# A change to a kernel

A Trainium2 kernel in raw Bass for eight cores. Each change is traced through the code before it is run; then its result is given, and at the end why.

## The inputs

From the reference program:

~~~python
kernel_name = 'mk_decoder_preln_d1_seqx_r8_e34ec3'
~~~

The reference program's inputs, by name, type and shape, before any split over the cores:

~~~text
x: float32 [16, 128, 256]
ctx_512: float32 [16, 128, 64]
L0_attn_W_qkv: float32 [256, 3072]
L0_attn_W_out: float32 [2048, 256]
L0_attn_s: float32 [1, 8, 4]
L0_xattn_Wq: float32 [2048, 256]
L0_xattn_w_kc_q: float32 [16, 128, 192]
L0_xattn_w_kc_kv: float32 [16, 128, 64]
L0_xattn_W_qr: float32 [16, 192, 64]
L0_xattn_W_kr: float32 [16, 64, 64]
L0_xattn_Wo: float32 [256, 2048]
L0_ffn_router_w: float32 [8, 256]
L0_ffn_norm_w: float32 [256]
L0_ffn_gate_w: float32 [8, 256, 128]
L0_ffn_up_w: float32 [8, 256, 128]
L0_ffn_down_w: float32 [8, 128, 256]
~~~

## The kernel

This version passes the check below. Parts that the changes do not touch are left out, as marked.

~~~python
import numpy as np
import concourse.bass as bass
from concourse import mybir
from contextlib import ExitStack
F32 = mybir.dt.float32
F32R = mybir.dt.float32r
I32 = mybir.dt.int32
ALU = mybir.AluOpType
ACT = mybir.ActivationFunctionType
AX = mybir.AxisListType
NCORES = 8
BATCHES = 16
NB = BATCHES // NCORES
P = 128
D = 256
DC = D // P
HD = 64
LN_EPS = 1e-5
RMS_EPS = 1e-6
MASKED = -3.0e38
SU, CU = 4, 2
SELF = NB * SU
UNITS = SELF + NB * CU
NSTAGE = 6
ROOT_MAGIC = 0x5f3759df
ALSO_TIMES = [HD ** -0.5, -1.0, 0.5]
RSTEPS = 8
WARM = (0, 0)
PROJ = ["k", "q0", "q1", "q2", "q3", "v"]
ROPED = ["k", "q0", "q1", "q2", "q3"]
NPROJ, NROPE = len(PROJ), len(ROPED)
ROPE_BUF = {"k": 0, "q0": 1, "q1": 2, "q2": 0, "q3": 2}
ROPE_BEFORE = {"k": 3 - NROPE, "q0": 1 - NROPE, "q1": 4 - NROPE, "q2": 0, "q3": 2}
SPLIT_OUT, SPLIT_FFN, NSPLIT = 6, 10, 16
EXPERT_ORDER = [4, 5, 0, 1, 2, 3]
OUT_STEP = {1: 0, 2: 1, 3: 2, 4: 3}
EXPERT_STEP = {5: [0], 6: [1], 7: [2], 8: [3], 10: [4, 5]}
def self_inputs(n):
    b, u = divmod(n, SU)
    own = lambda *what: [(b, w) for w in what]
    next_ = lambda *what: [(b + 1, w) for w in what if b + 1 < NB]
    if n >= SELF:
        return [], [], []
    return [(own("q2", "q3") if b == 0 else own("q2"), own("q2"), own("q1")),
            (own("v") if b == 0 else own("q3", "v"), own("q3"), own("q2")),
            (next_("k", "q0"), next_("k", "q0"), own("q3")),
            (next_("q1"), next_("q1"), next_("k", "q0"))][u]
TURNS = [("ln", 0), ("k", 0), ("q0", 0)]
BANKS = [("proj", 0, s) for s in range(3)]
MID = {3: [("b", 0)], 5: [("at", 1)], 6: [("a", 1)], 7: [("a", 3)], 8: [("n", 0)], 9: [("n", 2)]}
EARLY = {5: [("a", 0)], 6: [("at", 3)]}
LATE = {1: [("g", 0)], 2: [("g", 1)], 3: [("b", 1)], 4: [("at", 0)], 5: [("at", 2)], 6: [("a", 2)],
        7: [("cq", 0), ("cq", 1)], 8: [("n", 1)]}
for _n in range(10):
    _made, _, _turned = self_inputs(_n)
    _qk = [(_w, _b) for _b, _w in _turned] + ([("ln", 1)] if _n == 1 else [])
    _weights = [("p0", _n - 2), ("p1", _n - 2)] if _n >= 2 else []
    TURNS += _weights + _qk if _n == 3 else _qk + _weights
    TURNS += {5: [("kv", 0)], 7: [("ln", 2)], 8: [("kv", 1)]}.get(_n, [])
    _banks = [("proj", _b, PROJ.index(_w)) for _b, _w in _made]
    BANKS += _banks[:1] + MID.get(_n, []) + EARLY.get(_n, []) + _banks[1:] + LATE.get(_n, [])
TURNS += [("p0", 8), ("p1", 8), ("ln", 3), ("p0", 9), ("p1", 9), ("p0", 10), ("p1", 10), ("p0", 11), ("p1", 11),
          ("h", 0), ("h", 1), ("h", 2), ("h", 3)]
BANKS += [("n", 3), ("cq", 3), ("gate", 0), ("up", 0), ("gate", 2), ("up", 2)]
def decoder_layer(nc, x, ctx, wqkv, wout, sink, wqr_t, wkr_t, wkcq_t, wq, wkckv, wo_t, router, norm_w,
                  experts, ident, mask, rope, rope_c, tri, out):
    with ExitStack() as stack:
        def sb(name, shape, dt=F32):
            return stack.enter_context(nc.sbuf_tensor(name, shape, dt))
        def sem(name):
            return stack.enter_context(nc.semaphore(name))
        def bank(name):
            return stack.enter_context(nc.psum_tensor(name, [P, 512], F32))
        def over(name, shape, dt, host, skip):
            return nc.alloc_sbuf_tensor_at(name, shape, dt, offset=nc.lookup_mloc(host).addr + skip)
        stage = [sb(f"stage{i}", [P, 1024]) for i in range(NSTAGE)]
        big_w = [sb(f"big_w_{x}", [P, 6144], F32R) for x in ("hi", "lo")]
        wqkv_sb = [w[:].rearrange("p (s c n) -> p s c n", s=NPROJ, c=DC) for w in big_w]
        gate_sb = [w[:, 0:2048].rearrange("p (c n) -> p c n", c=DC) for w in big_w]
        up_sb = [w[:, 2048:4096].rearrange("p (c n) -> p c n", c=DC) for w in big_w]
        down_sb = [w[:, 4096:6144].rearrange("p (e n) -> p e n", e=8) for w in big_w]
        wout_sb = [sb(f"wout_{x}", [P, 16, D], F32R) for x in ("hi", "lo")]
        wqr_sb = sb("wqr_sb", [96, 2, 16, HD])
        wkr_sb = sb("wkr_sb", [P, 8, 2 * HD])
        wkckv_sb = over("wkckv_sb", [P, 16, HD], F32, "wkr_sb", 0)
        wkcq_sb = sb("wkcq_sb", [96, 2, 16, P])
        wo_sb = over("wo_sb", [P, 16, D], F32, "wkcq_sb", 0)
        wq_sb = over("wq_sb", [P, 16, D], F32, "big_w_lo", 0)
        fold_g = [sb(f"fold_g{v}", [P, 512]) for v in range(2)]
        fold_at = [over(f"fold_at{i}", [P, 512], F32, f"fold_g{i}", 0) for i in range(2)]
        fold_a = over("fold_a", [P, DC, 8, P], F32, "wqr_sb", 0)
        fold_n = [over(f"fold_n_{x}", [P, 8, D], F32R, f"wout_{x}", 0) for x in ("hi", "lo")]
        ident_sb = sb("ident_sb", [P, P])
        mask_sb = sb("mask_sb", [P, P])
        no_mask = sb("no_mask", [P, P])
        sink_sb = sb("sink_sb", [P, 32])
        rope_sb = sb("rope_sb", [P, 2, 2, 16])
        rope_c_sb = sb("rope_c_sb", [P, 2, HD])
# ... lines 99 to 103 left out
        X = sb("X", [P, NB, D])
# ... lines 105 to 156 left out
        w_hi, qkv_lo, wout_lo, expert_lo = [sem(f"w_{x}") for x in ("hi", "qkv_lo", "wout_lo", "expert_lo")]
        x_added, stats, norm_step, scale_ready = [sem(x) for x in ("x_added", "stats", "norm_step", "scale_ready")]
        xn_ready, ln_turned, xn_t_hi, xn_t_ready = sem("xn_ready"), sem("ln_turned"), sem("xn_t_hi"), sem("xn_t_ready")
        projected, v_out = sem("projected"), sem("v_out")
        plain_out, rot_done, roped_done, qk_turned = sem("plain_out"), sem("rot_done"), sem("roped_done"), sem("qk_turned")
        k_ready, q_ready = sem("k_ready"), sem("q_ready")
        zeroed = sem("zeroed")
# ... lines 164 to 167 left out
        pv_done, o_hi, o_ready, o_used = sem("pv_done"), sem("o_hi"), sem("o_ready"), sem("o_used")
        g_done, g_out, b_done, b_out = sem("fold_g_done"), sem("fold_g_out"), sem("fold_b_done"), sem("fold_b_out")
        at_done, at_out = sem("fold_at_done"), sem("fold_at_out")
        a_done, a_out = sem("fold_a_done"), sem("fold_a_out")
        n_done, n_hi, n_out = sem("fold_n_done"), sem("fold_n_hi"), sem("fold_n_out")
        kv_part, kv_copied, kv_turned, kv_ready = [sem(f"kv_{x}") for x in ("part", "copied", "turned", "ready")]
# ... lines 174 to 181 left out
        def flat(t):
            return t[:].rearrange("p a b -> p (a b)")
        def landing(k):
            return stage[k % NSTAGE][:], (ld_stage[k % NSTAGE], 16 * (k // NSTAGE + 1))
        def split_place(k):
            if SPLIT_OUT <= k < SPLIT_FFN:
                return [flat(w)[:, (k - SPLIT_OUT) * 1024:(k - SPLIT_OUT + 1) * 1024] for w in wout_sb]
            k = k if k < SPLIT_OUT else EXPERT_ORDER[k - SPLIT_FFN]
            return [w[:, k * 1024:(k + 1) * 1024] for w in big_w]
        def split_lo(k):
            if k < SPLIT_OUT:
                return qkv_lo, k + 1
            return (wout_lo, k - SPLIT_OUT + 1) if k < SPLIT_FFN else (expert_lo, k - SPLIT_FFN + 1)
        def turn_bank(*item):
            return turn_ps[TURNS.index(item) % 2]
        def proj_bank(*item):
            return proj_ps[BANKS.index(item) % 2]
        def wait_turn_bank(pe, *item):
            i = TURNS.index(item) - 2
            if i < 0:
                return
            kind, which = TURNS[i]
            if kind == "ln":
                pe.wait_ge(xn_t_ready, which + 1)
            elif kind == "k":
                pe.wait_ge(k_ready, which + 1)
            elif kind[0] == "q":
                pe.wait_ge(q_ready, SU * which + int(kind[1]) + 1)
            elif kind == "p0":
                pe.wait_ge(p_t0_ready, which + 1)
            elif kind == "p1":
                pe.wait_ge(p_t1_ready, which + 1)
            elif kind == "kv":
                pe.wait_ge(kv_ready, which + 1)
            else:
                pe.wait_ge(h_t_ready, which + 1)
        def wait_proj_bank(pe, *item):
            i = BANKS.index(item) - 2
            if i < 0:
                return
            kind, which = BANKS[i][0], BANKS[i][-1]
            if kind == "proj" and PROJ[which] == "v":
                pe.wait_ge(v_out, BANKS[i][1] + 1)
            elif kind == "proj":
                pe.wait_ge(rot_done, NROPE * BANKS[i][1] + which + 1)
            else:
                free = {"g": g_out, "b": b_out, "at": at_out, "a": a_out, "n": n_out, "cq": cq_ready,
                        "gate": silu_ready, "up": up_read}[kind]
                pe.wait_ge(free, which + 1)
        def hidden_there(i):
            return (hidden_first, i + 1) if i < 2 else (hidden_ready, i - 1)
        def gate_bank(i):
            return proj_bank("gate", i) if i % 2 == 0 else score_ps[0]
        def up_bank(i):
            return proj_bank("up", i) if i % 2 == 0 else score_ps[1]
        def latent_query_bank(i):
            return score_ps[0] if i == CU else proj_bank("cq", i)
        def proj_scale(b, what):
            return ln_also[0][:, b:b + 1] if what[0] == "q" else ln_rs[0][:, b, 0:1]
        def norm_bank(k):
            return turn_bank("ln", k)[:, 0:D] if k < 2 * NB else y_ps[:, D:2 * D]
        def queries_of(n):
            return q_t[n % 2]
        def last_of_batch(n):
            return n in (SU - 1, SELF - 1, SELF + CU - 1, UNITS - 1)
        def first_of_batch(n):
            return n == 0 or last_of_batch(n - 1)
        def scaled_here(part, b):
            return part == 1 and b == 0
        def halves_of(n):
            return 2 if n >= UNITS - CU else 1
        def parts_done(n, half):
            return n + 1 if halves_of(n) == 1 else UNITS - CU + 2 * (n - UNITS + CU) + half + 1
        def heads_in(n, half):
            return slice(0, 8) if halves_of(n) == 1 else slice(4 * half, 4 * half + 4)
        def batch_of(n):
            return n // SU if n < SELF else (n - SELF) // CU
        def nothing():
            pass
        block = stack.enter_context(nc.Block())
        @block.sync
        def _(sp):
            def load_chunk(k, src):
                if k >= NSTAGE:
                    sp.wait_ge(*split_lo(k - NSTAGE))
                    if k - NSTAGE < NPROJ:
                        sp.wait_ge(projected, k - NSTAGE + 1)
                place, (loaded, _) = landing(k)
                sp.dma_start(place, src).then_inc(loaded, 16)
            def load_expert(i):
                load_chunk(SPLIT_FFN + i, experts[:, EXPERT_ORDER[i]])
# ... lines 273 to 279 left out
            load_chunk(2, wqkv[:, 2])
            for k in range(3, NPROJ):
                load_chunk(k, wqkv[:, k])
            sp.dma_start(wqr_sb[:], wqr_t).then_inc(ld_wqr, 16)
# ... lines 284 to 290 left out
            for k in range(3):
                load_chunk(SPLIT_OUT + k, wout[:, k])
            sp.wait_ge(projected, NPROJ + PROJ.index("q0") + 1)
            sp.dma_start(wq_sb[:, 0:8], wq[:, 0:8]).then_inc(ld_wq[0], 16)
            load_chunk(SPLIT_OUT + 3, wout[:, 3])
            sp.wait_ge(g_done, 2)
            sp.dma_start(wo_sb[:], wo_t).then_inc(ld_wo, 16)
            load_expert(0)
            sp.wait_ge(projected, NPROJ + PROJ.index("q2") + 1)
            sp.dma_start(wq_sb[:, 8:16], wq[:, 8:16]).then_inc(ld_wq[1], 16)
            load_expert(1)
# ... lines 302 to 310 left out
        def _(pe):
            def turn(dst, src):
                return nc.tensor.transpose(dst, src, ident_sb[:])
# ... lines 314 to 327 left out
            def turn_norm(k):
                pe.wait_ge(xn_ready, k + 1)
                if k < 2 * NB:
                    wait_turn_bank(pe, "ln", k)
                else:
                    pe.wait_ge(x_added, k - NB + 1)
                ps = norm_bank(k)
                for c in range(DC):
                    last = turn(ps[:, c * P:(c + 1) * P], xn[k % 2][:, c * P:(c + 1) * P])
                last.then_inc(ln_turned, 1)
            def project(b, what):
                seq = PROJ.index(what)
                wait_proj_bank(pe, "proj", b, seq)
                if b == 0:
                    pe.wait_ge(xn_t_ready, 1)
                    place, loaded = landing(seq)
                    pe.wait_ge(*loaded)
                    chunk = place.rearrange("p (c n) -> p c n", c=DC)
                    for c in range(DC):
                        last = nc.tensor.matmul(proj_bank("proj", b, seq)[:], xn_whole[:, c, :], chunk[:, c, :],
                                                start=c == 0, stop=c == DC - 1)
                    last.then_inc(projected, 1)
                    return
                if seq == 0:
                    pe.wait_ge(xn_t_hi, b)
                pe.wait_ge(w_hi, seq + 1)
                accumulate(proj_bank("proj", b, seq)[:],
                           [([t[:, c, :] for t in xn_t[b]], [w[:, seq, c, :] for w in wqkv_sb]) for c in range(DC)],
                           True, True, (xn_t_ready, b + 1), right_lo=split_lo(seq)).then_inc(projected, 1)
            def turn_qk(b, what):
                pe.wait_ge(roped_done, b * NROPE + ROPED.index(what) + 1)
                wait_turn_bank(pe, what, b)
                ps = turn_bank(what, b)
                src = roped[ROPE_BUF[what]][:].rearrange("p a b c -> p (a b c)")
                for m in range(4):
                    last = turn(ps[:, m * P:(m + 1) * P], src[:, m * P:(m + 1) * P])
                last.then_inc(qk_turned, 1)
# ... lines 365 to 429 left out
            def head(i, j):
                return 8 * (i // 4) + 4 * j + i % 4
# ... lines 432 to 443 left out
            def fold_keys(v):
                wait_proj_bank(pe, "b", v)
                pe.wait_ge(g_out, v + 1)
                pe.wait_ge(ld_wkr, 16)
                for m in range(4):
                    last = nc.tensor.matmul(proj_bank("b", v)[:, m * P:(m + 1) * P], fold_g[v][:, m * P:(m + 1) * P],
                                            wkr_sb[:, 4 * v + m, :], start=True, stop=True)
                last.then_inc(b_done, 1)
            def fold_inputs(t):
                wait_proj_bank(pe, "at", t)
                pe.wait_ge(b_out, t // 2 + 1)
                pe.wait_ge(ld_wq[t // 2], 16)
                for i in range(2):
                    for j in range(2):
                        cols = slice(((2 * t + i) % 4) * P + j * HD, ((2 * t + i) % 4) * P + (j + 1) * HD)
                        last = nc.tensor.matmul(proj_bank("at", t)[j * HD:(j + 1) * HD, i * D:(i + 1) * D],
                                                fold_b[t // 2][:, cols], wq_sb[:, head(2 * t + i, j), :],
                                                start=True, stop=True)
                last.then_inc(at_done, 1)
            def turn_inputs(t):
                wait_proj_bank(pe, "a", t)
                pe.wait_ge(at_out, t + 1)
                for c in range(DC):
                    for i in range(2):
                        last = turn(proj_bank("a", t)[:, (2 * c + i) * P:(2 * c + i + 1) * P],
                                    fold_at[t % 2][:, i * D + c * P:i * D + (c + 1) * P])
                last.then_inc(a_done, 1)
# ... lines 471 to 495 left out
            def turn_latents(b):
                pe.wait_ge(kv_copied, 1)
                wait_turn_bank(pe, "kv", b)
                turn(turn_bank("kv", b)[:, 0:P], latents[:, b].rearrange("p a d -> p (a d)")).then_inc(kv_turned, 1)
            fill = {"g": fold_queries, "b": fold_keys, "at": fold_inputs, "a": turn_inputs, "n": fold_outputs,
                    "cq": latent_queries}
            def logits(b):
                pe.wait_ge(xn_t_ready, 2 * NB + b + 1)
                pe.wait_ge(rw_ready, 4)
                accumulate(y_ps[:, 0:8],
                           [([t[:, c, :] for t in xn_t[b]], [w[:, c, :] for w in router_w]) for c in range(DC)],
                           True, True, (xn_t_ready, 2 * NB + b + 1)).then_inc(logit_done, 1)
# ... lines 508 to 534 left out
            def turn_hidden(b, half):
                i = 2 * b + half
                pe.wait_ge(*hidden_there(i))
                wait_turn_bank(pe, "h", i)
                for e in range(4):
                    last = turn(turn_bank("h", i)[:, e * P:(e + 1) * P], hidden[half][:, e * P:(e + 1) * P])
                last.then_inc(h_turned, 1)
# ... lines 542 to 552 left out
            def keep_busy(count):
                for _ in range(count):
                    nc.tensor.matmul(y_ps[:, 0:P], no_mask[:], no_mask[:], start=True, stop=True)
# ... lines 556 to 562 left out
            turn_qk(0, "k")
            project(0, "q1")
            turn_qk(0, "q0")
            for n in range(10):
# ... lines 567 to 578 left out
                if n >= 2:
                    turn_weights(n - 2, MID.get(n, ()) if n < 9 else ())
                if n == 9:
                    fold_outputs(2)
                for b, what in turned if n == 3 else ():
                    turn_qk(b, what)
                for b, what in made if n == 3 else ():
                    project(b, what)
                for piece, i in EARLY.get(n, ()):
                    fill[piece](i)
                if n == 7:
# ... lines 590 to 596 left out
                for b, what in made[1:]:
                    project(b, what)
                for piece, i in LATE.get(n, ()):
                    fill[piece](i)
                if n in (3, 4, 5):
# ... lines 602 to 639 left out
            experts_up(1, 1)
            experts_out(1, 0, lambda: turn_hidden(1, 1))
            experts_out(1, 1)
        @block.vector
        def _(dve):
            steps = [0]
            def then(ins):
                steps[0] += 1
                mine = steps[0]
                ins.then_inc(norm_step, 1)
                yield
                dve.wait_ge(norm_step, mine)
# ... lines 652 to 664 left out
            def statistics(k, b):
                nc.vector.bn_stats(ln_st[:, k, :], X[:, b, :]).then_inc(stats, 1)
            def center_tokens(k, b, scale=None):
                if k >= 2:
                    dve.wait_ge(ln_turned, k - 1)
                if k == NB:
                    dve.wait_ge(at_done, 2)
                nc.vector.tensor_scalar(xn[k % 2], X[:, b, :], ln_mv[:, k, 0:1], scale, ALU.subtract,
                                        *(() if scale is None else (ALU.mult,))).then_inc(xn_ready, 1)
            def also(part, seqs):
                nc.vector.tensor_scalar(ln_also[part][:, seqs], ln_rs[part][:, seqs, 0], ALSO_TIMES[part], None,
                                        ALU.mult).then_inc(scale_ready, 1)
            def first_norms():
                for b in range(NB):
# ... lines 679 to 688 left out
            def residual_and_norm(i):
                b, part = i % NB, 1 + i // NB
                k = NB + i
                dve.wait_ge(o_used, (SU * (i + 1)) if i < NB else SELF + CU * (i - NB + 1))
                nc.vector.tensor_tensor(X[:, b, :], y_ps[:, 0:D], X[:, b, :], ALU.add).then_inc(x_added, 1)
                yield
                dve.wait_ge(x_added, i + 1)
                statistics(k, b)
                yield
                dve.wait_ge(stats, k + 1)
                yield from then(nc.vector.bn_aggr(ln_mv[:, k, :], ln_st[:, k, :]))
                if not scaled_here(part, b):
                    center_tokens(k, b)
                own, rms = root[0][:, 0:1], root[0][:, 1:2]
                yield from then(nc.vector.tensor_scalar(own, ln_mv[:, k, 1:2], LN_EPS, None, ALU.add))
                if part == 2:
                    yield from then(nc.vector.reciprocal(rms, own))
                    nc.vector.tensor_scalar(ln_square[:, b:b + 1], rms, 2.0, None, ALU.mult)
                    yield from then(nc.vector.tensor_scalar(rms, rms, ln_mv[:, k, 1:2], RMS_EPS, ALU.mult, ALU.add))
                yield from inverse_root(ln_rs[part][:, b, 0:part], part)
                if scaled_here(part, b):
                    center_tokens(k, b, ln_rs[part][:, b, 0:1])
                if part == 2:
                    nc.vector.tensor_tensor(ln_both[:, b:b + 1], ln_rs[2][:, b, 0:1], ln_rs[2][:, b, 1:2], ALU.mult)
                also(part, slice(b, b + 1))
            def weave(chain, *others):
                for other in others:
                    next(chain, None)
                    other()
                for _ in chain:
                    pass
            def steps_of(chain, count):
                return [lambda: next(chain, None)] * count
            def low_half(dst, whole, hi):
                return nc.vector.tensor_tensor(dst, whole, hi.bitcast(F32), ALU.subtract)
            def split(k):
                dve.wait_ge(w_hi, k + 1)
                hi, lo = split_place(k)
                low_half(lo, landing(k)[0], hi).then_inc(split_lo(k)[0], 1)
            def take_tokens(k, hi_too=False):
                hi, lo = xn_t[k % 2]
                if hi_too:
                    dve.wait_ge(ln_turned, k + 1)
                    nc.vector.tensor_copy(flat(hi), norm_bank(k)).then_inc(xn_t_hi, 1)
                dve.wait_ge(xn_t_hi, k if k < NB else k - NB)
                low_half(flat(lo), norm_bank(k), flat(hi)).then_inc(xn_t_ready, 1)
            def rotate(b, what):
                r, seq = ROPED.index(what), PROJ.index(what)
                i = b * NROPE + r
                src = proj_bank("proj", b, seq)[:].rearrange("p (h t a d) -> p h t a d", t=2, a=2, d=16)[:, :, :, 0, :]
                dve.wait_ge(plain_out, i + 1)
                if i >= 2:
                    dve.wait_ge(roped_done, i - 1)
                for x in range(2):
                    last = nc.vector.scalar_tensor_tensor(
                        out=rot[i % 2][:, x], in0=src, scalar=proj_scale(b, what),
                        in1=rope_sb[:, x][:, None].to_broadcast([P, 8, 2, 16]), op0=ALU.mult, op1=ALU.mult)
                last.then_inc(rot_done, 1)
            def add_rotated(b, what):
                i = b * NROPE + ROPED.index(what)
                dve.wait_ge(rot_done, i + 1)
                dst = roped[ROPE_BUF[what]][:].rearrange("p h (t a) d -> p h t a d", a=2)[:, :, :, 0, :]
                for t in range(2):
                    last = nc.vector.tensor_tensor(dst[:, :, t, :], rot[i % 2][:, 0, :, t, :],
                                                   rot[i % 2][:, 1, :, 1 - t, :], ALU.add)
                last.then_inc(roped_done, 1)
            def peaks(n, others=(), middle=()):
                buf, u, masked = n % 4, n % SU, n < SELF
                if n >= 4:
                    dve.wait_ge(p_turned, 2 * (n - 3))
                b = batch_of(n)
                if masked:
                    dve.wait_ge(sink_ready, SU)
                elif not scaled_here(1, b):
                    dve.wait_ge(scale_ready, b + 2)
                for half in range(2):
                    dve.wait_ge(scored, 2 * n + half + 1)
                    nc.vector.memset(gate_keeper[:, 2 * buf + half:2 * buf + half + 1], 0.0)
                    for i in range(4):
                        h = 4 * half + i
                        last = nc.vector.tensor_tensor_reduce(
                            out=rows[buf][:, h, 1:P + 1], in0=score_ps[half][:, i * P:(i + 1) * P],
                            in1=(mask_sb if masked else no_mask)[:],
                            scale=-1.0 if masked or scaled_here(1, b) else ln_also[1][:, b:b + 1],
                            scalar=rows[buf][:, h, P + 1:P + 2] if masked else -MASKED,
                            op0=ALU.add, op1=ALU.min, accum_out=neg_peak[:, buf, h:h + 1])
                        if i == 3:
                            last.then_inc(peaked, 1)
                        if h < len(others):
                            others[h]()
                    for piece in middle if half == 0 else ():
                        piece()
            def inverse_sums(n, half=0):
                buf, heads = n % 4, heads_in(n, half)
                dve.wait_ge(exped, parts_done(n, half))
                nc.vector.reciprocal(inv_sum[:, buf, heads], row_sum[:, buf, heads])\
                    .then_inc(inv_ready, 1)
            def normalise_last():
                n = UNITS - 1
                dve.wait_ge(inv_ready, parts_done(n, 1))
                nc.vector.tensor_tensor(probs[n % 4][:, 6:8, :], probs[n % 4][:, 6:8, :],
                                        inv_sum[:, n % 4, 6:8][:, :, None].to_broadcast([P, 2, P]), ALU.mult)\
                    .then_inc(last_normed, 1)
            def take_weights(n, both=False):
                if n:
                    dve.wait_ge(pv_done, n)
                for j in range(2 if both else 1):
                    dve.wait_ge(p_turned, 2 * n + j + 1)
                    nc.vector.tensor_copy(probs_t[j][:], turn_bank(f"p{j}", n)[:])\
                        .then_inc((p_t0_ready, p_t1_ready)[j], 1)
            def take_heads(n):
                dve.wait_ge(o_hi, n + 1)
                hi, lo = head_out[n % 2]
                low_half(flat(lo), pv_ps[:], flat(hi)).then_inc(o_ready, 1)
            def fold_b_out(v):
                dve.wait_ge(b_done, v + 1)
                if v == 0:
                    dve.wait_ge(ln_turned, NB)
                else:
                    dve.wait_ge(qk_turned, NROPE + ROPED.index("q0") + 1)
                nc.vector.tensor_copy(fold_b[v][:], proj_bank("b", v)[:]).then_inc(b_out, 1)
            def fold_a_out(t):
                dve.wait_ge(a_done, t + 1)
                nc.vector.tensor_copy(fold_a[:, :, 2 * t:2 * t + 2, :],
                                      proj_bank("a", t)[:].rearrange("p (c i k) -> p c i k", c=DC, i=2))\
                    .then_inc(a_out, 1)
            def fold_n_out(t):
                dve.wait_ge(n_hi, t + 1)
                hi, lo = [flat(w)[:, t * 512:(t + 1) * 512] for w in fold_n]
                low_half(lo, proj_bank("n", t)[:], hi).then_inc(n_out, 1)
            def router_weights():
                dve.wait_ge(ld_ffn, 16 * 3)
                for c in range(DC):
                    nc.vector.tensor_scalar(router_f[:, c, :], router_sb[:, c, :], norm_sb[:, c:c + 1], None,
                                            ALU.mult).then_inc(rw_ready, 1)
                dve.wait_ge(rw_ready, 2)
                nc.vector.tensor_copy(router_w[0][:], router_f[:]).then_inc(rw_ready, 1)
                dve.wait_ge(rw_ready, 3)
                low_half(router_w[1][:], router_f[:], router_w[0][:]).then_inc(rw_ready, 1)
            def router(b):
                k = [0]
                def step(ins):
                    k[0] += 1
                    mine = b * RSTEPS + k[0]
                    ins.then_inc(r_step, 1)
                    yield
                    dve.wait_ge(r_step, mine)
# ... lines 836 to 846 left out
                yield from step(nc.vector.reduce_sum(r_rank[:], r_gt[:], AX.X))
                dve.wait_ge(scale_ready, NB + b + 2)
                nc.vector.tensor_scalar(r_arg[:], r_log[:], r_max[:], ln_both[:, b:b + 1], ALU.subtract, ALU.mult)\
                    .then_inc(r_arg_ready, 1)
# ... lines 851 to 859 left out
            def gate_silu(b, half):
                i = 2 * b + half
                dve.wait_ge(gate_tanh, i + 1)
                if b:
                    dve.wait_ge(*hidden_there(i - 2))
                nc.vector.scalar_tensor_tensor(out=gate_s[half], in0=gate_t[half], scalar=1.0,
                                               in1=gate_bank(i)[:], op0=ALU.add, op1=ALU.mult)\
                    .then_inc(silu_ready, 1)
            def gate_times_up(half):
                i = 2 + half
                dve.wait_ge(h_turned, i - 1)
                if half == 0:
                    dve.wait_ge(silu_ready, i + 1)
                    dve.wait_ge(up_read, i + 1)
                else:
                    dve.wait_ge(gates_weighed, 1)
                    dve.wait_ge(up_done, i + 1)
                nc.vector.tensor_tensor(hidden[half], gate_s[half], up_w[half] if half == 0 else up_bank(i)[:],
                                        ALU.mult).then_inc(hidden_ready, 1)
            def weigh_gates():
                dve.wait_ge(silu_ready, 2 * NB)
                by_expert = gate_s[1].rearrange("p (e t) -> p e t", e=4)
                nc.vector.tensor_tensor(by_expert, by_expert, r_cw[1][:, 4:8][:, :, None].to_broadcast([P, 4, P]),
                                        ALU.mult).then_inc(gates_weighed, 1)
            def take_hidden(b, half):
                dve.wait_ge(h_t_hi, 2 * b + half + 1)
                hi, lo = hidden_t[half]
                low_half(flat(lo), turn_bank("h", 2 * b + half)[:], flat(hi)).then_inc(h_t_ready, 1)
            def expert_residual(b):
                dve.wait_ge(down_done, 2 * b + 2)
                nc.vector.tensor_tensor(X[:, b, :], (pv_ps, y_ps)[b][:, 0:D], X[:, b, :], ALU.add)\
                    .then_inc(y_added, 1)
            dve.wait_ge(zeroed, 1)
            dve.wait_ge(ld_x, 16)
            weave(first_norms())
            dve.wait_ge(ld_rope, 16)
            split(0)
            rotate(0, "k")
            add_rotated(0, "k")
            rotate(0, "q0")
            add_rotated(0, "q0")
            split(1)
            rotate(0, "q1")
            split(2)
            dve.wait_ge(ld_const, 16 * 2)
            fold_out = {"b": fold_b_out, "a": fold_a_out, "n": fold_n_out}
            for n in range(10):
                _, rotated, _ = self_inputs(n)
                peaks(n, middle=[lambda: take_heads(6)] if n == 9 else ())
                if n >= 4 and n not in (7, 9):
                    take_heads(n - 3)
                if n and n != 7:
                    inverse_sums(n - 1)
                if n == 3:
                    take_heads(0)
                if n == 1:
                    take_tokens(1)
                if n >= 2 and n not in (3, 7, 9):
                    take_weights(n - 2)
                for b, what in rotated:
                    rotate(b, what)
                if n < 3:
                    split(3 + n)
                if n == 3:
                    router_weights()
                if n == 9:
                    take_heads(7)
                    inverse_sums(9)
                for piece, i in MID.get(n, []) + EARLY.get(n, []):
                    if piece in fold_out and n not in (7, 9):
                        fold_out[piece](i)
                for piece, i in LATE.get(n, []):
                    if piece in fold_out and n != 6:
                        fold_out[piece](i)
                if n == 6:
                    weave(residual_and_norm(0))
                    fold_a_out(3)
                    take_heads(4)
                    inverse_sums(6)
            weave(residual_and_norm(1), *[nothing] * 4, lambda: fold_n_out(2), nothing, lambda: fold_n_out(3), nothing,
                  lambda: take_heads(8))
            peaks(10)
            take_heads(9)
            norm_2, router_0 = residual_and_norm(2), router(0)
            inverse_sums(10)
            peaks(11, [nothing] * 4 + [lambda: inverse_sums(10, 1)] + steps_of(norm_2, 3))
            weave(norm_2, nothing, lambda: inverse_sums(11), lambda: take_weights(10, both=True),
                  lambda: inverse_sums(11, 1), normalise_last, lambda: take_tokens(4, hi_too=True),
                  nothing, lambda: take_heads(10), *steps_of(router_0, 1))
            weave(router_0, *[nothing] * 3, lambda: take_heads(11))
            gate_silu(0, 0)
            weave(residual_and_norm(3), *[nothing] * 6, lambda: gate_silu(0, 1), nothing, lambda: take_tokens(5))
            take_hidden(0, 0)
            weave(router(1))
            gate_silu(1, 0)
            take_hidden(0, 1)
            gate_times_up(0)
            gate_silu(1, 1)
            weigh_gates()
            take_hidden(1, 0)
            gate_times_up(1)
            expert_residual(0)
            take_hidden(1, 1)
            expert_residual(1)
        @block.scalar
        def _(act):
            def split(k):
                place, loaded = landing(k)
                act.wait_ge(*loaded)
                if k >= SPLIT_FFN:
                    act.wait_ge(projected, NB * NPROJ)
                nc.scalar.activation(split_place(k)[0], place, ACT.Copy).then_inc(w_hi, 1)
            def take_tokens(k):
                act.wait_ge(ln_turned, k + 1)
                if k == 0 or NB <= k < 2 * NB:
                    nc.scalar.activation(flat(xn_tf[k % 2] if k else xn_whole), norm_bank(k), ACT.Copy)\
                        .then_inc(xn_t_ready, 1)
                else:
                    nc.scalar.activation(flat(xn_t[k % 2][0]), norm_bank(k), ACT.Copy)\
                        .then_inc(xn_t_hi, 1)
            def take_plain(b, what):
                seq = PROJ.index(what)
                act.wait_ge(projected, b * NPROJ + seq + 1)
                act.wait_ge(scale_ready, 1)
                ps = proj_bank("proj", b, seq)
                scale = proj_scale(b, what)
                if what == "v":
                    nc.scalar.activation(v_n[b][:].rearrange("p a b -> p (a b)"), ps[:], ACT.Copy, scale=scale)\
                        .then_inc(v_out, 1)
                    return
                if b * NROPE + ROPE_BEFORE[what] >= 0:
                    act.wait_ge(qk_turned, b * NROPE + ROPE_BEFORE[what] + 1)
                dst = roped[ROPE_BUF[what]][:].rearrange("p h (t a) d -> p h t a d", a=2)[:, :, :, 1, :]
                src = ps[:].rearrange("p (h t a d) -> p h t a d", t=2, a=2, d=16)[:, :, :, 1, :]
                nc.scalar.activation(dst, src, ACT.Copy, scale=scale).then_inc(plain_out, 1)
            def take_qk(b, what):
                act.wait_ge(qk_turned, b * NROPE + ROPED.index(what) + 1)
                ps = turn_bank(what, b)
                if what == "k":
# ... lines 999 to 1004 left out
            def take_latents(b):
                act.wait_ge(kv_turned, b + 1)
                act.wait_ge(scored, 2 * SU * (b + 1))
                nc.scalar.activation(k_t[b][:, 0, :], turn_bank("kv", b)[:, 0:P], ACT.Copy).then_inc(kv_ready, 1)
            def take_latent_queries(i):
                act.wait_ge(cq_done, i + 1)
                act.wait_ge(scored, 2 * (SELF + i) - 2)
                nc.scalar.activation(flat(queries_of(SELF + i)), latent_query_bank(i)[:], ACT.Copy)\
                    .then_inc(cq_ready, 1)
            def exponentials(n, between):
                buf = n % 4
                count = P + 1 if n < SELF else P
                act.wait_ge(peaked, 2 * n + 1)
                for h in range(8):
                    if h == 4:
                        between()
                        act.wait_ge(peaked, 2 * n + 2)
                    last = nc.scalar.activation(rows[buf][:, h, 0:count], rows[buf][:, h, 1:1 + count], ACT.Exp,
                                                bias=neg_peak[:, buf, h:h + 1], scale=-1.0,
                                                accum_out=row_sum[:, buf, h:h + 1])
                    if h == 7 or (h == 3 and halves_of(n) == 2):
                        last.then_inc(exped, 1)
            def take_weights(n, both=False):
                if n:
                    act.wait_ge(pv_done, n)
                if both:
                    act.wait_ge(p_turned, 2 * n + 1)
                    nc.scalar.activation(probs_t[0][:], turn_bank("p0", n)[:], ACT.Copy).then_inc(p_t0_ready, 1)
                act.wait_ge(p_turned, 2 * n + 2)
                nc.scalar.activation(probs_t[1][:], turn_bank("p1", n)[:], ACT.Copy).then_inc(p_t1_ready, 1)
            def take_heads(n):
                act.wait_ge(pv_done, n + 1)
                if n >= 2:
                    act.wait_ge(o_used, n - 1)
                nc.scalar.activation(flat(head_out[n % 2][0]), pv_ps[:], ACT.Copy).then_inc(o_hi, 1)
            def fold_g_out(v):
                act.wait_ge(g_done, v + 1)
                nc.scalar.activation(fold_g[v][:], proj_bank("g", v)[:], ACT.Copy).then_inc(g_out, 1)
            def fold_at_out(t):
                act.wait_ge(at_done, t + 1)
                if t < 2:
                    act.wait_ge(b_done, 2)
                else:
                    act.wait_ge(a_done, t - 1)
                nc.scalar.activation(fold_at[t % 2][:], proj_bank("at", t)[:], ACT.Copy).then_inc(at_out, 1)
            def fold_a_out(t):
                act.wait_ge(a_done, t + 1)
                nc.scalar.activation(fold_a[:, :, 2 * t:2 * t + 2, :],
                                     proj_bank("a", t)[:].rearrange("p (c i k) -> p c i k", c=DC, i=2), ACT.Copy)\
                    .then_inc(a_out, 1)
            def fold_n_out(t):
                act.wait_ge(n_done, t + 1)
                act.wait_ge(o_used, SU + t // 2 + 1)
                nc.scalar.activation(flat(fold_n[0])[:, t * 512:(t + 1) * 512], proj_bank("n", t)[:], ACT.Copy)\
                    .then_inc(n_hi, 1)
            def router_exp(b):
                act.wait_ge(r_arg_ready, b + 1)
                nc.scalar.activation(r_exp[:], r_arg[:], ACT.Exp).then_inc(r_exped, 1)
            def gate_tanhs(b, half):
                act.wait_ge(gate_done, 2 * b + half + 1)
                act.wait_ge(scale_ready, NB + b + 2)
                if b:
                    act.wait_ge(silu_ready, 2 * b + half - 1)
                nc.scalar.activation(gate_t[half], gate_bank(2 * b + half)[:], ACT.Tanh,
                                     scale=ln_also[2][:, b:b + 1]).then_inc(gate_tanh, 1)
# ... lines 1070 to 1082 left out
            def take_hidden(b, half):
                i = 2 * b + half
                act.wait_ge(h_turned, i + 1)
                if b:
                    act.wait_ge(down_done, i - 1)
                nc.scalar.activation(flat(hidden_t[half][0]), turn_bank("h", i)[:], ACT.Copy).then_inc(h_t_hi, 1)
# ... lines 1089 to 1096 left out
            split(2)
            take_plain(0, "q1")
            take_qk(0, "q0")
            split(3)
            fold_out = {"g": fold_g_out, "at": fold_at_out, "n": fold_n_out}
            for n in range(10):
                made, _, turned = self_inputs(n)
                def between():
                    for b, what in turned if n == 3 else ():
                        take_qk(b, what)
                    for b, what in made[:1]:
                        take_plain(b, what)
                    if n in (0, 1):
                        split(4 + n)
                    for piece, i in MID.get(n, ()):
                        if piece == "at":
                            fold_at_out(i)
                    if n >= 2 and n not in (3, 7, 9):
                        take_weights(n - 2)
                    if n == 9:
                        take_heads(7)
                        fold_n_out(2)
                    if n == 7:
                        take_latent_queries(1)
                    for piece, i in EARLY.get(n, ()):
                        if piece == "at":
                            fold_at_out(i)
                for b, what in turned if n != 3 else ():
                    take_qk(b, what)
                if n == 1:
                    take_tokens(1)
                if n >= 3:
                    take_heads(n - 3)
                if n in (3, 7, 9):
                    take_weights(n - 2, both=True)
                if n == 7:
                    take_tokens(2)
                    take_latent_queries(0)
                exponentials(n, between)
                for b, what in made[1:]:
                    take_plain(b, what)
                if n in (5, 8):
                    take_latents(n // 8)
                if n == 6:
                    fold_a_out(2)
                for piece, i in (MID.get(n, []) if n == SELF else []) + LATE.get(n, []):
                    if piece in fold_out:
                        fold_out[piece](i)
                if n in OUT_STEP:
                    split(SPLIT_OUT + OUT_STEP[n])
                for i in EXPERT_STEP.get(n, ()):
                    split(SPLIT_FFN + i)
            take_weights(8, both=True)
            take_tokens(3)
            fold_n_out(3)
            take_heads(8)
            take_weights(9, both=True)
            split(SPLIT_FFN + 4)
            take_latent_queries(2)
            split(SPLIT_FFN + 5)
            take_latent_queries(3)
            exponentials(10, lambda: take_heads(9))
            exponentials(11, nothing)
            take_heads(10)
            take_weights(11, both=True)
            take_heads(11)
            router_exp(0)
            gate_tanhs(0, 0)
            scale_up(0, 0)
            gate_tanhs(0, 1)
            take_tokens(5)
            take_hidden(0, 0)
            scale_up(0, 1)
            router_exp(1)
            gate_tanhs(1, 0)
            take_hidden(0, 1)
            scale_up(1, 0)
# ... lines 1174 to 1177 left out
        def _(pool):
            def normalise(n):
                for half in range(halves_of(n)):
                    pool.wait_ge(inv_ready, parts_done(n, half))
                    heads = heads_in(n, half)
                    if n == UNITS - 1 and half == 1:
                        heads = slice(4, 6)
                    count = heads.stop - heads.start
                    nc.gpsimd.tensor_tensor(probs[n % 4][:, heads, :], probs[n % 4][:, heads, :],
                                            inv_sum[:, n % 4, heads][:, :, None].to_broadcast([P, count, P]), ALU.mult)\
                        .then_inc(normed, 1)
            def add_rotated(b, what):
                i = b * NROPE + ROPED.index(what)
                pool.wait_ge(rot_done, i + 1)
                dst = roped[ROPE_BUF[what]][:].rearrange("p h (t a) d -> p h t a d", a=2)[:, :, :, 0, :]
                for t in range(2):
                    last = nc.gpsimd.tensor_tensor(dst[:, :, t, :], rot[i % 2][:, 0, :, t, :],
                                                   rot[i % 2][:, 1, :, 1 - t, :], ALU.add)
                last.then_inc(roped_done, 1)
            def split(k):
                pool.wait_ge(w_hi, k + 1)
                if k >= SPLIT_FFN and EXPERT_ORDER[k - SPLIT_FFN] < 4:
                    pool.wait_ge(at_done, 4)
                hi, lo = split_place(k)
                nc.gpsimd.tensor_tensor(lo, landing(k)[0], hi.bitcast(F32), ALU.subtract)\
                    .then_inc(split_lo(k)[0], 1)
            def place_sinks(u):
                nc.gpsimd.tensor_scalar(rows[u][:, :, P + 1].rearrange("p (j m) -> p m j", j=2),
                                        sink_sb[:, 8 * u:8 * u + 8].rearrange("p (m j) -> p m j", j=2), -1.0, None,
                                        ALU.mult).then_inc(sink_ready, 1)
            def gate_times_up(half):
                pool.wait_ge(silu_ready, half + 1)
                pool.wait_ge(up_read, half + 1)
                nc.gpsimd.tensor_tensor(hidden[half], gate_s[half], up_w[half], ALU.mult).then_inc(hidden_first, 1)
            def rotate_latents():
                pool.wait_ge(ld_ctx, 16 * 2)
                half = HD // 2
                nc.gpsimd.tensor_tensor(ctx_cos[:], ctx_sb[:], rope_c_sb[:, 0][:, None].to_broadcast([P, NB, HD]),
                                        ALU.mult).then_inc(kv_part, 1)
                pool.wait_ge(kv_part, 1)
                nc.gpsimd.tensor_tensor(ctx_sb[:], ctx_sb[:], rope_c_sb[:, 1][:, None].to_broadcast([P, NB, HD]),
                                        ALU.mult).then_inc(kv_part, 1)
                pool.wait_ge(kv_part, 2)
                for side in range(2):
                    nc.gpsimd.tensor_tensor(latents[:, :, side, 0:half], ctx_cos[:, :, 0:half], ctx_sb[:, :, half:HD],
                                            ALU.add)
                    last = nc.gpsimd.tensor_tensor(latents[:, :, side, half:HD], ctx_cos[:, :, half:HD],
                                                   ctx_sb[:, :, 0:half], ALU.add)
                last.then_inc(kv_copied, 1)
            nc.gpsimd.memset(no_mask[:], 0.0).then_inc(zeroed, 1)
            pool.wait_ge(ld_const, 16 * 2)
            for u in range(SU):
                place_sinks(u)
            pool.wait_ge(roped_done, 2)
            add_rotated(0, "q1")
            for n in range(12):
                if n:
                    normalise(n - 1)
                for b, what in self_inputs(n)[1]:
                    add_rotated(b, what)
                if n in OUT_STEP:
                    split(SPLIT_OUT + OUT_STEP[n])
                if n == 4:
                    rotate_latents()
                for i in EXPERT_STEP.get(n, ()):
                    split(SPLIT_FFN + i)
            normalise(11)
            for half in range(2):
                gate_times_up(half)
def _rope_tables():
    inv = np.power(np.float32(1.0 / 1024.0), np.linspace(0.0, 1.0, 16, dtype=np.float32)).astype(np.float32)
    theta = (np.arange(P, dtype=np.float32)[:, None] * inv[None, :]).astype(np.float32)
    cos, sin = np.cos(theta.astype(np.float64)), np.sin(theta.astype(np.float64))
    rope = np.stack([np.stack([cos, cos], 1), np.stack([-sin, sin], 1)], 1)
    inv_c = (np.float32(1.0) / np.power(np.float32(10000.0), np.arange(0, HD, 2, dtype=np.float32)
                                        / np.float32(HD))).astype(np.float32)
    freqs = (np.arange(P, dtype=np.float32)[:, None] * inv_c[None, :]).astype(np.float32).astype(np.float64)
    sin_c, cos_c = np.repeat(np.sin(freqs), 2, -1), np.repeat(np.cos(freqs), 2, -1)
    signed = np.concatenate([sin_c[:, HD // 2:], -sin_c[:, :HD // 2]], -1)
    return rope.astype(np.float32), np.stack([cos_c, signed], 1).astype(np.float32)
def _layouts(x, ctx_512, L0_attn_W_qkv, L0_attn_W_out, L0_attn_s, L0_xattn_Wq, L0_xattn_w_kc_q,
             L0_xattn_w_kc_kv, L0_xattn_W_qr, L0_xattn_W_kr, L0_xattn_Wo, L0_ffn_router_w,
             L0_ffn_norm_w, L0_ffn_gate_w, L0_ffn_up_w, L0_ffn_down_w):
    def rows(w):
        return w.reshape(-1, P, *w.shape[1:]).swapaxes(0, 1)
    wq = L0_attn_W_qkv[:, :2048].reshape(D, 4, 2, 4, HD).transpose(0, 1, 3, 2, 4).reshape(D, 4, 512)
    wk, wv = L0_attn_W_qkv[:, 2048:2560], L0_attn_W_qkv[:, 2560:3072]
    banks = np.stack([{"k": wk, "v": wv}.get(s) if s in "kv" else wq[:, int(s[1])] for s in PROJ], 1)
    wqkv = banks.reshape(DC, P, NPROJ, 512).transpose(1, 2, 0, 3).reshape(P, NPROJ, 1024)
    wout = L0_attn_W_out.reshape(4, 2, 4, HD, D).transpose(0, 2, 1, 3, 4).reshape(2048, D)
    sink = L0_attn_s.reshape(4, 2, 4).transpose(0, 2, 1).reshape(32)
    rope, rope_c = _rope_tables()
    pos = np.arange(P)
    q, k = pos[:, None], pos[None, :]
    mask = np.where((q >= k) & (q < k + 64), MASKED, 0.0).astype(np.float32)
    by_head = lambda w: w.transpose(2, 0, 1)
    wqr = L0_xattn_W_qr.transpose(1, 0, 2).reshape(2, 96, 16, HD).swapaxes(0, 1)
    wkr = np.zeros((2, HD, 2, 4, 2, HD), np.float32)
# ... lines 1276 to 1278 left out
    wkcq = by_head(L0_xattn_w_kc_q).reshape(2, 96, 16, P).transpose(1, 0, 2, 3)
    inward = lambda w: rows(w.transpose(1, 0, 2).reshape(D, 1024))
    down = L0_ffn_down_w.transpose(1, 0, 2).reshape(P, 2, 1024)
    experts = np.concatenate([inward(L0_ffn_gate_w), inward(L0_ffn_up_w), down], 1)
# ... lines 1283 to 1289 left out
def kernel(**inputs):
# ... lines 1291 to 1297 left out
    for name, a in laid_out.items():
        shares = a.reshape(NCORES, NB, *a.shape[1:]) if name in split else [a] * NCORES
        for core in range(NCORES):
            arrays[core][f"in_{name}"] = np.ascontiguousarray(shares[core])
        args[name] = nc.dram_tensor(f"in_{name}", shares[0].shape, mybir.dt.from_np(a.dtype),
                                    kind="ExternalInput").ap()
    args["out"] = nc.dram_tensor("out_y", (NB, P, D), F32, kind="ExternalOutput").ap()
# ... lines 1305 to 1308 left out
~~~

## The check

Each version is built for the chip and then run in the instruction-level simulator with its race detector on. The run must end, and the outputs must be finite and agree with the reference within bounds. A version can fail by a data race, a semaphore race, a deadlock, NaN or inf, wrong values, a read of memory that it has not written, or a refusal by the build. The simulator fills memory that was never written with NaN and refuses most reads of bytes that still belong to an earlier tile.

## Change 1, to the kernel above

~~~diff
--- before.py
+++ after.py
@@ -34,7 +34,7 @@
 SPLIT_OUT, SPLIT_FFN, NSPLIT = 6, 10, 16
 EXPERT_ORDER = [4, 5, 0, 1, 2, 3]
 OUT_STEP = {1: 0, 2: 1, 3: 2, 4: 3}
-EXPERT_STEP = {5: [0], 6: [1], 7: [2], 8: [3], 10: [4, 5]}
+EXPERT_STEP = {5: [0], 7: [1], 8: [2], 9: [3], 10: [4, 5]}
 def self_inputs(n):
     b, u = divmod(n, SU)
     own = lambda *what: [(b, w) for w in what]
@@ -223,7 +223,8 @@
             if kind == "proj" and PROJ[which] == "v":
                 pe.wait_ge(v_out, BANKS[i][1] + 1)
             elif kind == "proj":
-                pe.wait_ge(rot_done, NROPE * BANKS[i][1] + which + 1)
+                pe.wait_ge(rot_done, NROPE * BANKS[i][1] + ROPED.index(PROJ[which]) + 1)
+                pe.wait_ge(plain_out, NROPE * BANKS[i][1] + ROPED.index(PROJ[which]) + 1)
             else:
                 free = {"g": g_out, "b": b_out, "at": at_out, "a": a_out, "n": n_out, "cq": cq_ready,
                         "gate": silu_ready, "up": up_read}[kind]
@@ -736,7 +737,8 @@
                 r, seq = ROPED.index(what), PROJ.index(what)
                 i = b * NROPE + r
                 src = proj_bank("proj", b, seq)[:].rearrange("p (h t a d) -> p h t a d", t=2, a=2, d=16)[:, :, :, 0, :]
-                dve.wait_ge(plain_out, i + 1)
+                dve.wait_ge(projected, b * NPROJ + seq + 1)
+                dve.wait_ge(scale_ready, 1)
                 if i >= 2:
                     dve.wait_ge(roped_done, i - 1)
                 for x in range(2):
@@ -900,12 +902,14 @@
             add_rotated(0, "q0")
             split(1)
             rotate(0, "q1")
+            add_rotated(0, "q1")
             split(2)
             dve.wait_ge(ld_const, 16 * 2)
             fold_out = {"b": fold_b_out, "a": fold_a_out, "n": fold_n_out}
             for n in range(10):
                 _, rotated, _ = self_inputs(n)
-                peaks(n, middle=[lambda: take_heads(6)] if n == 9 else ())
+                peaks(n, middle=[lambda: take_heads(6)] if n == 9 else [
+                    lambda: fold_a_out(3), lambda: take_heads(4), lambda: inverse_sums(6)] if n == 7 else ())
                 if n >= 4 and n not in (7, 9):
                     take_heads(n - 3)
                 if n and n != 7:
@@ -918,6 +922,8 @@
                     take_weights(n - 2)
                 for b, what in rotated:
                     rotate(b, what)
+                    if b == 0:
+                        add_rotated(b, what)
                 if n < 3:
                     split(3 + n)
                 if n == 3:
@@ -933,9 +939,6 @@
                         fold_out[piece](i)
                 if n == 6:
                     weave(residual_and_norm(0))
-                    fold_a_out(3)
-                    take_heads(4)
-                    inverse_sums(6)
             weave(residual_and_norm(1), *[nothing] * 4, lambda: fold_n_out(2), nothing, lambda: fold_n_out(3), nothing,
                   lambda: take_heads(8))
             peaks(10)
@@ -1228,13 +1231,12 @@
             pool.wait_ge(ld_const, 16 * 2)
             for u in range(SU):
                 place_sinks(u)
-            pool.wait_ge(roped_done, 2)
-            add_rotated(0, "q1")
             for n in range(12):
                 if n:
                     normalise(n - 1)
                 for b, what in self_inputs(n)[1]:
-                    add_rotated(b, what)
+                    if b:
+                        add_rotated(b, what)
                 if n in OUT_STEP:
                     split(SPLIT_OUT + OUT_STEP[n])
                 if n == 4:
~~~

### Trace

1. The hunks in order.
 - `EXPERT_STEP`: expert splits 1, 2 and 3 move from n = 6, 7, 8 to n = 7, 8, 9, on the scalar engine (loop to 9) and on pool (loop to 11). Touches `big_w`, `w_hi`, `expert_lo`, `stage`.
 - `wait_proj_bank`: `rot_done` is indexed by `ROPED`, and a `plain_out` wait is added.
 - `rotate`: `plain_out >= i + 1` becomes `projected` and `scale_ready >= 1`.
 - Prologue: DVE adds `add_rotated(0, "q1")`.
 - `peaks(7)` gets middle pieces `fold_a_out(3)`, `take_heads(4)`, `inverse_sums(6)`, which leave the tail of n = 6.
 - DVE's loop adds `add_rotated` for b == 0, and pool keeps only b == 1. Pool loses `roped_done >= 2`.

2. Expert splits. Does the counting on `w_hi` still hold? ACT issues `split(10)` at n = 5, 11 at 7, 12 at 8, 13 at 9, then 14 and 15 after the loop, so the order is still ascending and `w_hi >= k + 1` names the right chunk. Pool's order is also ascending. `split(12)` targets expert 0, columns 0 to 1023 of `big_w_lo`, under `wq_sb`; pool has `pool.wait_ge(at_done, 4)`. Chunk 12 lands after `wout_lo >= 1`, which pool gives at n = 1. Nothing is wrong in the printed part; `experts_gate` and `experts_up` are left out.

3. `wait_proj_bank`. `PROJ` is k, q0, q1, q2, q3, v, so `which` and `ROPED.index(PROJ[which])` are both 0 to 4. The first edit changes no number. For b = 1, q2, both give 9. The added `plain_out` wait makes the next matmul wait for ACT as well as DVE before it reuses the bank, which covers the bank's overwrite.

4. `rotate` inputs. Is the product of the projection there? `projected >= b * 6 + seq + 1` is met after the matmul, and `proj_scale` for batch 0 is behind `scale_ready >= 1`, the same threshold that `take_plain` uses. `first_norms` is left out, so what that first increment covers is not shown. `rope_sb` keeps its `ld_rope` wait. The `rot[i % 2]` reuse at i >= 2 waits `roped_done >= i - 1`; for q1, i = 2, the value is 1, given by the DVE's first `add_rotated`. These inputs hold.

5. The same bank at once. The removed line was `dve.wait_ge(plain_out, i + 1)`. ACT's `take_plain` reads `ps = proj_bank("proj", b, seq)` after `projected >= b * 6 + seq + 1`. DVE's `rotate` now reads the same bank, all 128 partitions, after the same count. Take b = 0, q1, i = 2: both need `projected >= 3` and `scale_ready >= 1`; DVE also has `roped_done >= 1`. Does either wait for the other? `rotate` has no wait on `plain_out`, and `take_plain` none on `rot_done`. DVE's preceding `split(1)` needs `w_hi >= 2`, while ACT runs `take_plain(0, "q1")` after its `split(2)`, so that wait does not cover it. ScalarE and VectorE reads of one bank and quadrant are unordered. The Trainium skill's PSUM page counts exactly this pair, read against read, as a `PSUM_COLLISION` with wrong data for readers. Different columns of the bank do not help.

6. A middle trip, b = 1, q2, at n = 4. ACT takes the plain half inside `between()`, after `peaked >= 9`. DVE reaches `rotate(1, "q2")` after all of `peaks(4)`, `take_heads(1)`, `inverse_sums(3)` and `take_weights(2)`. Those wait on `o_hi`, `exped` and `p_turned`, none of which follows ACT's read of this bank. The overlap is open here too.

7. What else did the `plain_out` wait carry? `turn_qk` reads a whole `roped` buffer after only `pe.wait_ge(roped_done, ...)` and the turn bank's wait. ACT writes the `[..., 1, :]` parts and increments `plain_out`; `add_rotated` writes `[..., 0, :]` and increments `roped_done`. Formerly `plain_out` came before `rot_done`, which came before `roped_done`, so one wait covered both halves. Now `roped_done` says nothing of ACT's half.
 For q0, i = 1: DVE runs `rotate(0, "q0")` on `projected >= 2`, then gives `roped_done` = 2. PE issues `turn_qk(0, "k")`, `project(0, "q1")`, `turn_qk(0, "q0")`. The middle call waits for the bank of `("proj", 0, 0)`, so `plain_out >= 1`, k only. The turn bank's wait for q0 is `xn_t_ready >= 1`. Nothing printed needs `plain_out >= 2` before PE reads `roped[1]`. That is a read beside, or before, ACT's write. DVE's `split(0)` gives an order only if ACT's left-out start puts that copy before its own `split(0)`; those lines are not printed.

8. Later turns. For `turn_qk(1, "q0")` at n = 3 the turn bank waits `p_t1_ready >= 2`, which ACT gives at n = 3 after its n = 2 plain copies, so that one is ordered. For (0, q1) the turn bank gives only `k_ready >= 1`; whether an earlier `scores(0)` orders it lies in left-out lines. The gap of step 7 is therefore not at every turn.

9. Reuse of `roped` by the new DVE writer. Does `add_rotated(0, "q2")` overwrite k in buffer 0 too soon? `project(0, "q2")` comes after `turn_qk(0, "k")` on PE, matmuls complete in program order, and `projected >= 4` is waited for. For q3 over q1 in buffer 2, DVE has finished `peaks(1)`, whose scores use the turned q1. Both are covered. Batch 1 on pool follows `rot_done >= 6`, which DVE reaches after its five `roped_done` increments, so the count keeps its order.

10. Engine handover. Pool drops `roped_done >= 2`, which guarded its q1 increment against DVE's first two; q1 is now DVE's own, and `add_rotated` waits `rot_done >= i + 1`. Operands are three free dimensions in SBUF, legal on DVE.

11. The moved `fold_a_out(3)`, `take_heads(4)` and `inverse_sums(6)`. They now stand behind `scored >= 15`. `inverse_sums(6)` needs `exped >= 7`, from before `exponentials(7)`, and pool's `normalise(6)` is wanted only for n = 8. Whether PE's `scores(7)` is issued before work needing `o_ready >= 5` or `a_out >= 4` depends on left-out lines. No cycle can be drawn from what is printed.

12. Ranking. First stands the lost order between ACT and DVE on each projection bank, present from the first projections. With it comes PE's read of `roped` without ACT's half being ordered. Both are unordered accesses for a race detector. A deadlock at n = 7 is less supported. The forecast is a data race, a PSUM bank conflict included, in the batch 0 rotary stage.

Verdict before the run: it fails with a data race (chance of passing: 10 in 100).

### Result

The version failed with a data race.

~~~text
PsumBankConflict: PSUM bank conflict (core 0): DVE READ(proj_ps0) and the earlier Activation READ(proj_ps0) both use PSUM bank 0, partitions 0-31, and nothing orders them: the earlier instruction is Activation instruction #4 and engine DVE is only synchronized with Activation instructions through #3.
Prior Instruction I-1756 : ACT Activation wait:S[scale_ready]>=1 out=[dt.float32@roped0_set+16:[[512, 128], [32, 16], [1, 16]]] in=[dt.float32@proj_ps0_set+16:[[512, 128], [32, 16], [1, 16]], 0, dt.float32@ln_rs0_set:[[4, 128], [1, 1]], 0] func=ActivationFunctionType.Copy  update:S[plain_out]++1
Current Instruction I-1197 : DVE TensorScalarPtr wait:S[scale_ready]>=1 out=[dt.float32@rot0_set:[[512, 128], [1, 256]]] in=[dt.float32@proj_ps0_set:[[512, 128], [32, 16], [1, 16]], dt.float32@ln_rs0_set:[[4, 128], [1, 1]], dt.float32@rope_sb_set:[[64, 128], [0, 8], [1, 32]]] op0=AluOpType.mult reverse0=False op1=AluOpType.mult reverse1=False apply_transpose=False is_tensor_scalar_addr=False is_scalar_tensor_tensor=True is_tensor_tensor_scan=False negate_second_output=False 
~~~

## Trying a fix

Step 5 found this fault: I-1756 is ACT's `take_plain(0, "k")` on `proj_ps0`, its fourth instruction, and I-1197 is DVE's `rotate`, synchronized only through #3. Restoring `plain_out >= i + 1` in `rotate` orders every such pair and closes step 7's `roped` gap too.

~~~diff
--- before.py
+++ after.py
@@ -738,6 +738,5 @@
                 i = b * NROPE + r
                 src = proj_bank("proj", b, seq)[:].rearrange("p (h t a d) -> p h t a d", t=2, a=2, d=16)[:, :, :, 0, :]
-                dve.wait_ge(projected, b * NPROJ + seq + 1)
-                dve.wait_ge(scale_ready, 1)
+                dve.wait_ge(plain_out, i + 1)
                 if i >= 2:
                     dve.wait_ge(roped_done, i - 1)
~~~

ACT's copy now precedes DVE's read of the bank, and `roped_done` again implies both halves of `roped`, whichever engine adds. `plain_out` follows `projected` and `scale_ready` on ACT, so dropping those waits loses nothing. ACT's copies never wait for `rot_done` of the same projection, so no cycle arises there. The remaining risk is the pieces moved into `peaks(7)` and the later expert splits, which meet left-out PE lines; their usual places are no earlier, so a deadlock looks unlikely. Chance of passing: 88 in 100.

The patched version passed the check.

The run confirms that this order removes the conflict and that nothing after it fails in the simulator; the patched version was not run on a chip. The patch cures the fault. It gives up the start of `rotate` beside `take_plain` and keeps the rest of the change. No run tested the moved `peaks(7)` pieces or expert splits alone. The try's clause that their usual places are no earlier is false: before the change the three pieces stood at the tail of n = 6 and expert splits 1 to 3 at n = 6, 7 and 8, so both were earlier. That clause gives no ground against a deadlock; the passing run does, for the simulator.

## Why change 1 failed

The rule comes from the message, and the Trainium skill's PSUM page states it too: two different engines need an order per bank and quadrant, reads against reads included. Before the change, the `plain_out` wait gave that order, and `rot_done` implied that ACT's read was over.

A chip would be harmed if the reads overlap: the skill page measured `PSUM_COLLISION` and wrong data for ScalarE and VectorE readers. This version was not run on a chip.

The trace in hindsight. Step 5 decided it; its example was q1, while the run stopped on k.

One side detail is false. Step 10 says "three free dimensions in SBUF"; `dst[:, :, t, :]` and `rot[i % 2][:, 0, :, t, :]` each have two, 8 by 16.

Step 7's second fault, `turn_qk` reading `roped` before ACT's half, was not reported. Its printed waits do leave q0 open, subject to ACT's left-out start. The patched version does not have it, since `plain_out` precedes `rot_done` and `roped_done` there. Step 8's q1 doubt rested on left-out `scores`.

Step 11's doubt is settled for the simulator: the patched version keeps those moved calls and does not deadlock. The `plain_out` wait that the change added to `wait_proj_bank` is redundant there, since `rot_done` implies it.

To carry over. When a wait on another engine's completion is replaced by a wait on the shared producer, check whether both engines then touch the same PSUM bank and quadrant, reads included, and which later semaphores carried the old order onward.
